# Attention: weigh and sum the key tiles in pairs on the tensor engine, and re-pace the interleaved peak-score units

A Trainium2 kernel in raw Bass, reviewed for correctness before it was run.

## The reference

~~~python
import numpy as np
import jax
import jax.numpy as jnp
def _softmax(x, axis=-1):
    return jax.nn.softmax(x, axis=axis)
def _gelu(x):
    return jax.nn.gelu(x, approximate=True)
def _silu(x):
    return jax.nn.silu(x)
def _sigmoid(x):
    return jax.nn.sigmoid(x)
def _layernorm(x, axis=-1, eps=1e-05):
    m = jnp.mean(x, axis=axis, keepdims=True)
    v = jnp.var(x, axis=axis, keepdims=True)
    return (x - m) / jnp.sqrt(v + eps)
def _scatter_add(tgt, idx, src, axis=0):
    return tgt.at[idx].add(src)
def _segment_sum(src, seg, n):
    return jax.ops.segment_sum(src, seg, n)
kernel_name = 'mk_pixart_seq_d2_seqx_r2_ecfdef'
def setup_inputs(seed: int=0):
    np.random.seed(seed)
    _w = jnp.asarray
    def _rec_inputs():
        import jax
        import jax.numpy as jnp
        _rk = jax.random.key(seed)
        x = -0.0003929 + 0.9999 * jax.random.normal(jax.random.fold_in(_rk, 1), (2, 2048, 512), jnp.float32)
        _lenS = 2048 - jax.random.randint(jax.random.fold_in(_rk, 7), (2,), 0, max(1, 2048 // 4) + 1, jnp.int32)
        _lenS2 = 77 - jax.random.randint(jax.random.fold_in(_rk, 8), (2,), 0, max(1, 77 // 4) + 1, jnp.int32)
        _ctx_1024P = jax.random.normal(jax.random.fold_in(_rk, 11), (2, 16, 512), jnp.float32)
        _ctx_1024c = jax.random.dirichlet(jax.random.fold_in(_rk, 511), 0.3 * jnp.ones((16,), jnp.float32), (2, 77))
        _ctx_1024t = jnp.einsum('bsk,bkd->bsd', _ctx_1024c, _ctx_1024P)
        _ctx_1024t = _ctx_1024t * jax.lax.rsqrt(jnp.mean(jnp.square(_ctx_1024t)) + 1e-12) * 0.953939
        ctx_1024 = -1.39393e-06 + 0.999914 * (_ctx_1024t + 0.3 * jax.random.normal(jax.random.fold_in(_rk, 611), (2, 77, 512), jnp.float32))
        cond_1024 = -0.00920427 + 1.00102 * jax.random.normal(jax.random.fold_in(_rk, 12), (2, 512), jnp.float32)
        return (x, ctx_1024, cond_1024)
    x, ctx_1024, cond_1024 = _rec_inputs()
    def _L0_xcond_setup():
        import jax, jax.numpy as jnp
        import numpy as np
        EPS = 1e-05
        def _ada_ln(x, c, W_ss, b_ss):
            mu = jnp.mean(x, axis=-1, keepdims=True)
            var = jnp.mean((x - mu) ** 2, axis=-1, keepdims=True)
            h = (x - mu) / jnp.sqrt(var + EPS)
            ss = jax.nn.silu(c) @ W_ss + b_ss
            scale, bias = jnp.split(ss, 2, axis=-1)
            return (1.0 + scale)[:, None, :] * h + bias[:, None, :]
        key = jax.random.key(seed)
        ks = jax.random.split(key, 12)
        B, Lq, Lkv, H = (8, 1024, 256, 512)
        s = 0.02
        return {'x_q': jax.random.normal(ks[0], (B, Lq, H), jnp.float32), 'x_kv': jax.random.normal(ks[1], (B, Lkv, H), jnp.float32), 't_vec': jax.random.normal(ks[2], (B, H), jnp.float32), 'Wq': jax.random.normal(ks[3], (H, H), jnp.float32) * s, 'bq': jnp.zeros((H,), jnp.float32), 'Wkv': jax.random.normal(ks[4], (H, 2 * H), jnp.float32) * s, 'bkv': jnp.zeros((2 * H,), jnp.float32), 'Wp': jax.random.normal(ks[5], (H, H), jnp.float32) * s, 'bp': jnp.zeros((H,), jnp.float32), 'Wss_q': jax.random.normal(ks[6], (H, 2 * H), jnp.float32) * s, 'bss_q': jnp.zeros((2 * H,), jnp.float32), 'Wss_kv': jax.random.normal(ks[7], (H, 2 * H), jnp.float32) * s, 'bss_kv': jnp.zeros((2 * H,), jnp.float32)}
    _L0_xcond_all = _L0_xcond_setup()
    _L0_xcond_in = {k: v for k, v in _L0_xcond_all.items() if k in ('Wq', 'bq', 'Wkv', 'bkv', 'Wp', 'bp', 'Wss_q', 'bss_q', 'Wss_kv', 'bss_kv')}
    del _L0_xcond_all
    def _L1_xcond_setup():
        import jax, jax.numpy as jnp
        import numpy as np
        EPS = 1e-06
        H = 16
        def layer_norm(x, gamma=None, beta=None):
            x32 = x.astype(jnp.float32)
            mu = jnp.mean(x32, axis=-1, keepdims=True)
            var = jnp.var(x32, axis=-1, keepdims=True)
            y = (x32 - mu) * jax.lax.rsqrt(var + EPS)
            if gamma is not None:
                y = y * gamma + beta
            return y.astype(x.dtype)
        def mha(q, k, v):
            B, Nq, C = q.shape
            d = C // H
            qh = q.reshape(B, Nq, H, d)
            kh = k.reshape(B, k.shape[1], H, d)
            vh = v.reshape(B, v.shape[1], H, d)
            scores = jnp.einsum('bqhd,bkhd->bhqk', qh, kh) / jnp.sqrt(jnp.asarray(d, q.dtype))
            attn = jax.nn.softmax(scores, axis=-1)
            out = jnp.einsum('bhqk,bkhd->bqhd', attn, vh)
            return out.reshape(B, Nq, C)
        key = jax.random.key(seed)
        ks = jax.random.split(key, 24)
        B, N, C, M, Cc = (4, 1024, 512, 512, 512)
        hid = 4 * C
        s = 0.02
        return {'x': jax.random.normal(ks[0], (B, N, C), jnp.float32), 'mod': jax.random.normal(ks[1], (B, C), jnp.float32), 'context': jax.random.normal(ks[2], (B, M, Cc), jnp.float32), 'ada_w': jax.random.normal(ks[3], (C, 6 * C), jnp.float32) * s, 'ada_b': jnp.zeros((6 * C,), jnp.float32), 'qkv_w': jax.random.normal(ks[4], (C, 3 * C), jnp.float32) * s, 'qkv_b': jnp.zeros((3 * C,), jnp.float32), 'self_o_w': jax.random.normal(ks[5], (C, C), jnp.float32) * s, 'self_o_b': jnp.zeros((C,), jnp.float32), 'norm2_g': jnp.ones((C,), jnp.float32), 'norm2_b': jnp.zeros((C,), jnp.float32), 'q_w': jax.random.normal(ks[6], (C, C), jnp.float32) * s, 'q_b': jnp.zeros((C,), jnp.float32), 'kv_w': jax.random.normal(ks[7], (Cc, 2 * C), jnp.float32) * s, 'kv_b': jnp.zeros((2 * C,), jnp.float32), 'cross_o_w': jax.random.normal(ks[8], (C, C), jnp.float32) * s, 'cross_o_b': jnp.zeros((C,), jnp.float32), 'mlp_w1': jax.random.normal(ks[9], (C, hid), jnp.float32) * s, 'mlp_b1': jnp.zeros((hid,), jnp.float32), 'mlp_w2': jax.random.normal(ks[10], (hid, C), jnp.float32) * s, 'mlp_b2': jnp.zeros((C,), jnp.float32)}
    _L1_xcond_all = _L1_xcond_setup()
    _L1_xcond_in = {k: v for k, v in _L1_xcond_all.items() if k in ('ada_w', 'ada_b', 'qkv_w', 'qkv_b', 'self_o_w', 'self_o_b', 'norm2_g', 'norm2_b', 'q_w', 'q_b', 'kv_w', 'kv_b', 'cross_o_w', 'cross_o_b', 'mlp_w1', 'mlp_b1', 'mlp_w2', 'mlp_b2')}
    del _L1_xcond_all
    return {'x': x, 'ctx_1024': ctx_1024, 'cond_1024': cond_1024, 'L0_xcond_Wq': _L0_xcond_in['Wq'], 'L0_xcond_bq': _L0_xcond_in['bq'], 'L0_xcond_Wkv': _L0_xcond_in['Wkv'], 'L0_xcond_bkv': _L0_xcond_in['bkv'], 'L0_xcond_Wp': _L0_xcond_in['Wp'], 'L0_xcond_bp': _L0_xcond_in['bp'], 'L0_xcond_Wss_q': _L0_xcond_in['Wss_q'], 'L0_xcond_bss_q': _L0_xcond_in['bss_q'], 'L0_xcond_Wss_kv': _L0_xcond_in['Wss_kv'], 'L0_xcond_bss_kv': _L0_xcond_in['bss_kv'], 'L1_xcond_ada_w': _L1_xcond_in['ada_w'], 'L1_xcond_ada_b': _L1_xcond_in['ada_b'], 'L1_xcond_qkv_w': _L1_xcond_in['qkv_w'], 'L1_xcond_qkv_b': _L1_xcond_in['qkv_b'], 'L1_xcond_self_o_w': _L1_xcond_in['self_o_w'], 'L1_xcond_self_o_b': _L1_xcond_in['self_o_b'], 'L1_xcond_norm2_g': _L1_xcond_in['norm2_g'], 'L1_xcond_norm2_b': _L1_xcond_in['norm2_b'], 'L1_xcond_q_w': _L1_xcond_in['q_w'], 'L1_xcond_q_b': _L1_xcond_in['q_b'], 'L1_xcond_kv_w': _L1_xcond_in['kv_w'], 'L1_xcond_kv_b': _L1_xcond_in['kv_b'], 'L1_xcond_cross_o_w': _L1_xcond_in['cross_o_w'], 'L1_xcond_cross_o_b': _L1_xcond_in['cross_o_b'], 'L1_xcond_mlp_w1': _L1_xcond_in['mlp_w1'], 'L1_xcond_mlp_b1': _L1_xcond_in['mlp_b1'], 'L1_xcond_mlp_w2': _L1_xcond_in['mlp_w2'], 'L1_xcond_mlp_b2': _L1_xcond_in['mlp_b2']}
def reference(x, ctx_1024, cond_1024, L0_xcond_Wq, L0_xcond_bq, L0_xcond_Wkv, L0_xcond_bkv, L0_xcond_Wp, L0_xcond_bp, L0_xcond_Wss_q, L0_xcond_bss_q, L0_xcond_Wss_kv, L0_xcond_bss_kv, L1_xcond_ada_w, L1_xcond_ada_b, L1_xcond_qkv_w, L1_xcond_qkv_b, L1_xcond_self_o_w, L1_xcond_self_o_b, L1_xcond_norm2_g, L1_xcond_norm2_b, L1_xcond_q_w, L1_xcond_q_b, L1_xcond_kv_w, L1_xcond_kv_b, L1_xcond_cross_o_w, L1_xcond_cross_o_b, L1_xcond_mlp_w1, L1_xcond_mlp_b1, L1_xcond_mlp_w2, L1_xcond_mlp_b2):
    import jax
    import jax.numpy as jnp
    def _L0_xcond_ref(x_q, x_kv, t_vec, Wq, bq, Wkv, bkv, Wp, bp, Wss_q, bss_q, Wss_kv, bss_kv):
        import jax, jax.numpy as jnp
        import numpy as np
        EPS = 1e-05
        def _ada_ln(x, c, W_ss, b_ss):
            mu = jnp.mean(x, axis=-1, keepdims=True)
            var = jnp.mean((x - mu) ** 2, axis=-1, keepdims=True)
            h = (x - mu) / jnp.sqrt(var + EPS)
            ss = jax.nn.silu(c) @ W_ss + b_ss
            scale, bias = jnp.split(ss, 2, axis=-1)
            return (1.0 + scale)[:, None, :] * h + bias[:, None, :]
        B, Lq, H = x_q.shape
        Lkv = x_kv.shape[1]
        nh = 16
        dh = H // nh
        xq = _ada_ln(x_q, t_vec, Wss_q, bss_q)
        xkv = _ada_ln(x_kv, t_vec, Wss_kv, bss_kv)
        q = (xq @ Wq + bq).reshape(B, Lq, nh, dh)
        kv = (xkv @ Wkv + bkv).reshape(B, Lkv, 2, nh, dh)
        k = kv[:, :, 0]
        v = kv[:, :, 1]
        scores = jnp.einsum('bqhd,bkhd->bhqk', q, k) / jnp.sqrt(jnp.float32(dh))
        attn = jax.nn.softmax(scores, axis=-1)
        out = jnp.einsum('bhqk,bkhd->bqhd', attn, v).reshape(B, Lq, H)
        return x_q + (out @ Wp + bp)
    def _L1_xcond_ref(x, mod, context, ada_w, ada_b, qkv_w, qkv_b, self_o_w, self_o_b, norm2_g, norm2_b, q_w, q_b, kv_w, kv_b, cross_o_w, cross_o_b, mlp_w1, mlp_b1, mlp_w2, mlp_b2):
        import jax, jax.numpy as jnp
        import numpy as np
        EPS = 1e-06
        H = 16
        def layer_norm(x, gamma=None, beta=None):
            x32 = x.astype(jnp.float32)
            mu = jnp.mean(x32, axis=-1, keepdims=True)
            var = jnp.var(x32, axis=-1, keepdims=True)
            y = (x32 - mu) * jax.lax.rsqrt(var + EPS)
            if gamma is not None:
                y = y * gamma + beta
            return y.astype(x.dtype)
        def mha(q, k, v):
            B, Nq, C = q.shape
            d = C // H
            qh = q.reshape(B, Nq, H, d)
            kh = k.reshape(B, k.shape[1], H, d)
            vh = v.reshape(B, v.shape[1], H, d)
            scores = jnp.einsum('bqhd,bkhd->bhqk', qh, kh) / jnp.sqrt(jnp.asarray(d, q.dtype))
            attn = jax.nn.softmax(scores, axis=-1)
            out = jnp.einsum('bhqk,bkhd->bqhd', attn, vh)
            return out.reshape(B, Nq, C)
        C = x.shape[-1]
        m = jax.nn.silu(mod) @ ada_w + ada_b
        shift_msa, scale_msa, gate_msa, shift_mlp, scale_mlp, gate_mlp = [c[:, None, :] for c in jnp.split(m, 6, axis=-1)]
        h = layer_norm(x)
        h = h * (1.0 + scale_msa) + shift_msa
        qkv = h @ qkv_w + qkv_b
        q, k, v = jnp.split(qkv, 3, axis=-1)
        h = mha(q, k, v) @ self_o_w + self_o_b
        x = x + h * gate_msa
        h = layer_norm(x, norm2_g, norm2_b)
        q = h @ q_w + q_b
        kv = context @ kv_w + kv_b
        k, v = jnp.split(kv, 2, axis=-1)
        h = mha(q, k, v) @ cross_o_w + cross_o_b
        x = x + h
        h = layer_norm(x)
        h = h * (1.0 + scale_mlp) + shift_mlp
        h = jax.nn.gelu(h @ mlp_w1 + mlp_b1) @ mlp_w2 + mlp_b2
        x = x + h * gate_mlp
        return x
    x = _L0_xcond_ref(x, ctx_1024, cond_1024, L0_xcond_Wq, L0_xcond_bq, L0_xcond_Wkv, L0_xcond_bkv, L0_xcond_Wp, L0_xcond_bp, L0_xcond_Wss_q, L0_xcond_bss_q, L0_xcond_Wss_kv, L0_xcond_bss_kv)
    x = _L1_xcond_ref(x, cond_1024, ctx_1024, L1_xcond_ada_w, L1_xcond_ada_b, L1_xcond_qkv_w, L1_xcond_qkv_b, L1_xcond_self_o_w, L1_xcond_self_o_b, L1_xcond_norm2_g, L1_xcond_norm2_b, L1_xcond_q_w, L1_xcond_q_b, L1_xcond_kv_w, L1_xcond_kv_b, L1_xcond_cross_o_w, L1_xcond_cross_o_b, L1_xcond_mlp_w1, L1_xcond_mlp_b1, L1_xcond_mlp_w2, L1_xcond_mlp_b2)
    return x
_drawn_inputs = setup_inputs
def setup_inputs(seed=0):
    import zlib
    import numpy as np
    out = dict(_drawn_inputs(seed))
    spreads = {'L0_xcond_bq': (0.0, 2.0),
     'L0_xcond_bkv': (0.0, 0.1),
     'L0_xcond_bp': (0.0, 0.1),
     'L0_xcond_bss_q': (0.0, 0.8),
     'L0_xcond_bss_kv': (0.0, 0.343),
     'L1_xcond_ada_b': (0.0, 0.1),
     'L1_xcond_qkv_b': (0.0, 0.606),
     'L1_xcond_self_o_b': (0.0, 0.28),
     'L1_xcond_norm2_g': (1.0, 0.6),
     'L1_xcond_norm2_b': (0.0, 0.8),
     'L1_xcond_q_b': (0.0, 2.0),
     'L1_xcond_kv_b': (0.0, 0.1),
     'L1_xcond_cross_o_b': (0.0, 0.1),
     'L1_xcond_mlp_b1': (0.0, 0.545),
     'L1_xcond_mlp_b2': (0.0, 0.276)}
    factors = {'L0_xcond_Wq': 6.137, 'L0_xcond_Wss_q': 8.0, 'L1_xcond_qkv_w': 2.687, 'L1_xcond_q_w': 6.68}
    for name, (base, spread) in spreads.items():
        noise = np.random.default_rng([zlib.crc32(name.encode()), seed]).standard_normal(out[name].shape)
        drawn = base * np.exp(spread * noise) if base else spread * noise
        out[name] = jnp.asarray(drawn.astype(out[name].dtype))
    for name, factor in factors.items():
        out[name] = (out[name] * factor).astype(out[name].dtype)
    return out
~~~

## The kernel before

This version passed the check below.

Parts that the change does not touch are left out, as marked.

~~~python
from contextlib import ExitStack
import numpy as np
import concourse.bass as bass
from concourse import mybir
F32 = mybir.dt.float32
F32R = mybir.dt.float32r
ALU = mybir.AluOpType
ACT = mybir.ActivationFunctionType
AX = mybir.AxisListType
P = 128
B, T, C = 2, 2048, 512
S = 77
HEADS, DH = 16, 32
HID = 4 * C
KT = C // P
HT = HID // P
W = 512
CHUNKS = T // W
TT = W // P
GH = P // DH
GROUPS = HEADS // GH
SCALE = DH ** -0.5
PARTS = [(0, 0), (0, 1), (1, 0)]
DMA = 16
MODS = (2 + 2 + 6 + 1) * KT
def channels(ap):
    return ap.rearrange("(t p) n -> p t n", p=P)
def column(ap):
    return ap.rearrange("(t p) -> p t", p=P)
def chunk_after(i, b):
    return (i, 1) if b == 0 else (i + 1, 0)
def conditioning(nc, d, mod, gates, kv):
    NS, NA = 2 * C // P, 6 * C // P
    with nc.cleanup_on_exit(), ExitStack() as ctx:
        sb = lambda n, s, t=F32: ctx.enter_context(nc.sbuf_tensor("cn_" + n, s, t))
        sem = lambda n: nc.alloc_semaphore("cn_" + n)
        ps = ctx.enter_context(nc.psum_tensor("cn_ps", [P, 8, W], F32))
# ... lines 38 to 68 left out
        SMALL = 15
        @block.sync
        def _(sp):
            with nc.allow_non_contiguous_dma(reason="short vectors, once"):
# ... lines 73 to 76 left out
                for o, n, name in ((0, NS, "L0_xcond_bss_q"), (NS, NS, "L0_xcond_bss_kv"), (2 * NS, NA, "L1_xcond_ada_b")):
                    sp.dma_start(bias[:, o:o + n], column(d[name])).then_inc(small_in, DMA)
                for a, name in enumerate(("L0_xcond_bkv", "L1_xcond_kv_b")):
                    sp.dma_start(kbias[:, a], column(d[name][0:C])).then_inc(small_in, DMA)
                    sp.dma_start(vbias[:, a], d[name][C:2 * C].partition_broadcast(S)).then_inc(small_in, DMA)
# ... lines 82 to 84 left out
                sp.dma_start(mod[:, 2 * NS + NA:2 * NS + NA + KT, 1], column(d["L1_xcond_norm2_b"])).then_inc(small_in, DMA)
            for a, name in enumerate(("L0_xcond_Wss_q", "L0_xcond_Wss_kv")):
                sp.dma_start(wss[:, a], channels(d[name])).then_inc(wss_in, DMA)
            for a, name in enumerate(("L0_xcond_Wkv", "L1_xcond_kv_w")):
                sp.dma_start(wkv[:, a], channels(d[name])).then_inc(wkv_in, DMA)
            sp.dma_start(ada[:], channels(d["L1_xcond_ada_w"])).then_inc(ada_in, DMA)
# ... lines 91 to 102 left out
        def _(pe):
# ... lines 104 to 120 left out
            pe.wait_ge(wkv_in, DMA * 2)
            for n, a in enumerate((1, 0)):
                pe.wait_ge(ctx_out, 1 if a == 1 else 1 + B)
                for b in range(B):
# ... lines 125 to 155 left out
        def _(act):
# ... lines 157 to 160 left out
            act.activation(rstd[:], mv[:, :, 1], ACT.Sqrt, bias=epst[:, 0:1]).then_inc(sqrt_done, 1)
            for n, a in enumerate((1, 0)):
                for b in range(B):
                    act.wait_ge(k_done, n * B + b + 1)
# ... lines 165 to 169 left out
        def _(dve):
# ... lines 171 to 202 left out
            for b in range(B):
# ... lines 204 to 206 left out
                ins.then_inc(ctx_out, 1)
            for n, a in enumerate((1, 0)):
                for b in range(B):
                    dve.wait_ge(v_done, n * B + b + 1)
# ... lines 211 to 227 left out
def chunk_pass(nc, d, name, x_in, x_out, o_in, w_out, b_out, gate, eps, scale, shift, projections, values, plain=None):
    NM = sum(KT for _ in projections)
    TILES = NM + (TT if values else 0)
    RING = 4
    OS = 2 if plain is not None else 1
    XC = 2 if gate is None else 0
    with nc.cleanup_on_exit(), ExitStack() as ctx:
        sb = lambda n, s, t=F32: ctx.enter_context(nc.sbuf_tensor(f"{name}_{n}", s, t))
        sem = lambda n: nc.alloc_semaphore(f"{name}_{n}")
        po = ctx.enter_context(nc.psum_tensor(name + "_po", [P, 2, W], F32))
        pt = ctx.enter_context(nc.psum_tensor(name + "_pt", [P, 2, W], F32))
        pp = ctx.enter_context(nc.psum_tensor(name + "_pp", [P, RING, W], F32))
        ident = sb("ident", [P, P])
        weights = ([w_out] if o_in is not None else []) + [w for w, _, _ in projections] + ([values[0]] if values else [])
        NWT = len(weights)
# ... lines 243 to 282 left out
        if o_in is not None:
            small.append((orow[:], b_out.partition_broadcast(P)))
        if gate is not None:
            small += [(grow[:, b], gate[b].partition_broadcast(P)) for b in range(B)]
        if values:
            small.append((vrow[:], values[1].partition_broadcast(P)))
        m = 0
        for _, bias, _ in projections:
            small.append((pbias[:, m:m + KT], column(bias)))
            m += KT
        N = CHUNKS * B
# ... lines 294 to 375 left out
        def _(pe):
            def split_matmul(out_ap, lhs, rhs):
                for t in range(KT):
                    for q, (pm, pw) in enumerate(PARTS):
                        mm = pe.matmul(out_ap, lhs(pw, t), rhs(pm, t), start=(t == 0 and q == 0),
                                       stop=(t == KT - 1 and q == 2))
                return mm
            def output_projection(i, b):
                n = 2 * i + b
# ... lines 385 to 398 left out
            def project(i, b):
                n = 2 * i + b
                pe.wait_ge(u_lo, n + 2)
                for t in range(TILES):
                    pe.wait_ge(proj_out, n * TILES + t + 1)
                    w = NWT - len(projections) - (1 if values else 0) + t // KT
                    if t < NM:
                        mm = split_matmul(pp[:, t % RING], lambda s, k: wparts[:, w, s, k, t % KT * P:(t % KT + 1) * P],
# ... lines 407 to 411 left out
            def superstep(i, b, left):
# ... lines 413 to 420 left out
                if left > 1 and o_in is not None and plain is None:
                    turn(*chunk_after(i, b))
            pe.wait_ge(small_in, DMA * len(small))
            if NWT:
                pe.wait_ge(w_lo, NWT if o_in is None else 1)
# ... lines 426 to 437 left out
        def _(act):
            def split_o(i, b):
                n = 2 * i + b
                act.wait_ge(o_loaded, DMA * (n + 1))
                if not isinstance(n, int) or n >= OS:
                    act.wait_ge(x_ready if gate is None else gated_done, (n - OS + 1) * TT + 2)
                act.activation(os_[:, b % OS, 0], o[:], ACT.Copy).then_inc(o_hi, 1)
# ... lines 445 to 547 left out
                    ins = dve.tensor_tensor(us[:, b, 1, t], u[:, t], us[:, b, 0, t].bitcast(F32), ALU.subtract)
                ins.then_inc(u_lo, 1)
            def superstep(i, b, left):
                if plain is not None and left > 2:
                    split_o(i + 1, b)
                if o_in is None and left > 1:
                    split_u(*chunk_after(i, b))
                if o_in is not None and left > 1:
                    normalise(*chunk_after(i, b))
                    if plain is None and left > 2:
                        split_o(i + 1, b)
                if o_in is None and left > 2:
                    normalise(i + 1, b)
                evacuate(i, b)
                if plain is not None:
                    split_u(i, b)
                if o_in is not None and plain is None and left > 1:
                    split_u(*chunk_after(i, b))
            dve.memset(epst[:], eps).then_inc(rows_ready, 1)
            dve.sem_inc(proj_out, RING)
            dve.sem_inc(u_lo, 1)
            if o_in is not None:
                dve.sem_inc(o_lo, 1)
                dve.sem_inc(gated_done if gate is not None else x_ready, 2)
                split_o(0, 0)
            for k in range(NWT):
                dve.wait_ge(w_hi, k + 1)
                dve.tensor_tensor(wparts[:, k, 1], stage[:, k % 2], wparts[:, k, 0].bitcast(F32), ALU.subtract).then_inc(w_lo, 1)
            normalise(0, 0, True)
            if plain is None:
                split_u(0, 0)
            if o_in is not None:
                split_o(0, 1)
            else:
                normalise(0, 1)
            with dve.Fori(0, CHUNKS - 1) as i:
                for b in range(B):
                    superstep(i, b, 3)
            for b in range(B):
                superstep(CHUNKS - 1, b, B - b)
        if o_in is not None:
            @block.gpsimd
            def _(pool):
                pool.wait_ge(small_in, DMA * len(small))
                if gate is not None:
                    for b in range(B):
                        ins = pool.tensor_tensor(brow[:, b], orow[:], grow[:, b], ALU.mult)
                    ins.then_inc(rows_done, 1)
                    pool.wait_ge(rows_done, 1)
                def add_bias(i, b):
                    row = orow[:] if gate is None else brow[:, b]
                    pool.wait_ge(x_in_s[b], DMA * (i + 1))
                    pool.tensor_tensor(x[:, b], x[:, b], row.unsqueeze(1).to_broadcast([P, TT, C]), ALU.add).then_inc(biased, 1)
                with pool.Fori(0, CHUNKS) as i:
                    for b in range(B):
                        add_bias(i, b)
def attention(nc, d, name, q_in, k_in, v_in, o_out, keys):
    NKT = -(-keys // P)
    KR = keys // NKT
    KC = -(-keys // W)
    KW = keys // KC
    KE = KW + KW % 2
    if KC > 1:
        UNITS = [(h, [qt], kc) for h in range(GH) for qt in range(TT) for kc in range(KC)]
    else:
        UNITS = [(h, list(range(TT)), 0) for h in range(GH)]
    U = len(UNITS)
    QR = 4
    ER = 4
    POOLED = [t for t in range(NKT - 2) if t % 3 != 2] if NKT > 2 else []
    ADDS = max(len(POOLED) - 1, 0)
    STEPS = B * GROUPS * CHUNKS
    BODY = 2 * CHUNKS
    TURN_KT = max(NKT - 3, 0)
    TURN = GH * (TURN_KT + 1)
    HEAD = 14 if NKT > 1 else U
    TILES = GH * NKT + 1
    RING = 3
    LATE = 1 if NKT > 1 else 2
    DIVIDE_AT = range(6, 14, 2) if NKT > 1 else range(4)
    SETUP = 3 + KW % 2
    with nc.cleanup_on_exit(), ExitStack() as ctx:
        sb = lambda n, s, t=F32: ctx.enter_context(nc.sbuf_tensor(f"{name}_{n}", s, t))
        sem = lambda n: nc.alloc_semaphore(f"{name}_{n}")
        sm = ctx.enter_context(nc.psum_tensor(name + "_sm", [P, RING, W], F32))
        st = ctx.enter_context(nc.psum_tensor(name + "_st", [P, RING, W], F32))
        acc = ctx.enter_context(nc.psum_tensor(name + "_acc", [P, 2, W], F32))
        ident = sb("ident", [P, P])
        mask = sb("mask", [P, GH])
        ones = sb("ones", [P, DH])
        q = sb("q", [P, QR, GH, W], F32R)
        k = sb("k", [P, 2, GH, KC * KE], F32R)
        v = sb("v", [P, 2, NKT, P])
        e = sb("e", [P, ER, GH, W])
        if POOLED:
            esum = sb("esum", [P, GH, W])
        peak = sb("peak", [P, U])
        top = sb("top", [P, GH * TT])
        neg_hi = sb("neg_hi", [P, GH * TT], F32R)
        neg = sb("neg", [P, TT, P])
        rows = sb("rows", [P, 2, W])
        sums = sb("sums", [P, 2, 2, W])
        den_t = sb("den_t", [P, W])
        inv = sb("inv", [P, W // DH])
        inv_b = sb("inv_b", [P, W])
        inv_t = sb("inv_t", [P, 2, W])
        o = sb("o", [P, 2, W])
        small_in, set_up, pool_set_up = sem("small_in"), sem("set_up"), sem("pool_set_up")
        q_loaded = [sem(f"q_loaded{r}") for r in range(QR)]
        rows_ready = [sem(f"rows_ready{r}") for r in range(QR)]
        k_loaded, v_loaded = [sem("k_loaded0"), sem("k_loaded1")], [sem("v_loaded0"), sem("v_loaded1")]
        unit_done, unit_read = sem("unit_done"), sem("unit_read")
        top_done, neg_done, neg_ready = sem("top_done"), sem("neg_done"), sem("neg_ready")
        score_done, score_read, tile_used, e_added = sem("score_done"), sem("score_read"), sem("tile_used"), sem("e_added")
        divided, acc_read, scaled = sem("divided"), sem("acc_read"), sem("scaled")
        o_stored = [sem("o_stored0"), sem("o_stored1")]
        passed = sem("passed")
        block = ctx.enter_context(nc.Block())
        def exists(i, j):
            return not isinstance(i, int) or 0 <= BODY * i + j < STEPS
        def place(kt, h):
            return GH * kt + h + (GH * kt + h >= TURN)
        def number(i, j, p):
            return (BODY * i + j) * TILES + p + (p < TURN or exists(i, j + 1))
        def turned(i, j):
            return number(i, j - 1, TURN) if j else 0
        def bank_free(engine, i, j, p):
            near = p < 2 or (TURN < p <= TURN + RING and not exists(i, j + 1))
            engine.wait_ge(score_read, number(i, j, p) + near)
        def bank_of_unit(j, u):
            return (j % BODY + u) % RING
        def units_of_step(i, j):
            units = [(j + 1, u) for u in range(HEAD, U)] + [(j + 2, u) for u in range(HEAD)]
            return [(m, u) for m, u in units if exists(i, m)]
        def run(engine, step, first, late):
            for j in range(first):
                step(0, j)
            with engine.Fori(0, STEPS // BODY - 1) as i:
                for j in range(first, BODY + first):
                    step(i, j)
            for j in range(first, BODY + late):
                step(STEPS // BODY - 1, j)
        @block.sync
        def _(sp):
            for dst, src in ((ident[:], d["ident"]), (mask[:], d["mask"])):
                sp.dma_start(dst, src).then_inc(small_in, DMA)
            for s in o_stored:
                sp.sem_inc(s, DMA)
            def load_q(i, j):
                for row, part in enumerate((0, 0, 1)):
                    src = q_in[part].rearrange("b (g h r) t -> (b g) r h t", g=GROUPS, h=GH)
                    sp.dma_start(q[row * DH:(row + 1) * DH, j % QR].bitcast(F32),
                                 src[2 * i + j // CHUNKS, :, :, j % CHUNKS * W:(j % CHUNKS + 1) * W]
                                 ).then_inc(q_loaded[j % QR], DMA)
            def load_k(i, g):
                for row, part in enumerate((0, 1, 0)):
                    src = k_in[part].rearrange("b (g h r) t -> (b g) r h t", g=GROUPS, h=GH)
                    sp.dma_start(k[row * DH:(row + 1) * DH, g % 2, :, 0:keys].bitcast(F32),
                                 src[2 * i + g]).then_inc(k_loaded[g % 2], DMA)
            def load_v(i, g):
                sp.dma_start(v[0:KR, g % 2], v_in[(i + g // 2) // 2, :, bass.ds(((i + g // 2) % 2 * 2 + g % 2) * P, P)].rearrange("(t p) c -> p t c", p=KR)
                             ).then_inc(v_loaded[g % 2], DMA)
            def spread_rows(i, j):
                sp.wait_ge(score_read, turned(i, j) + 3)
                sp.dma_start(q[3 * DH:P, j % QR].bitcast(F32), rows[3 * DH:P, j % 2].unsqueeze(1).to_broadcast([DH, GH, W])
                             ).then_inc(rows_ready[j % QR], DMA)
            def store_o(i, j):
                sp.wait_ge(scaled, BODY * i + j + 3)
                sp.sem_inc(passed, 1)
                dst = o_out.rearrange("b (g p) t -> (b g) p t", p=P)
                sp.dma_start(dst[2 * i + j // CHUNKS, :, j % CHUNKS * W:(j % CHUNKS + 1) * W],
                             o[:, j % 2]).then_inc(o_stored[j % 2], DMA)
            def step(i, j):
                if exists(i, j - 1) and exists(i, j + QR - 1):
                    sp.wait_ge(score_done, (BODY * i + j) * TILES + 1)
                    sp.sem_inc(passed, 1)
                if exists(i, j + QR - 1):
                    load_q(i, j + QR - 1)
                if j % CHUNKS == 0 and exists(i, j + CHUNKS):
                    load_k(i, j // CHUNKS + 1)
                    if exists(i, j - 1):
                        sp.wait_ge(tile_used, (BODY * i + j) * NKT + ER)
                        sp.sem_inc(passed, 1)
                    load_v(i, j // CHUNKS + 1)
                if exists(i, j - LATE - 1):
                    store_o(i, j - LATE - 1)
                if exists(i, j + 1):
                    spread_rows(i, j + 1)
            load_q(0, 0)
            load_k(0, 0)
            load_v(0, 0)
            for j in range(1, QR - 1):
                load_q(0, j)
            spread_rows(0, 0)
            run(sp, step, LATE + 1, LATE + 1)
            for s in o_stored:
                sp.wait_ge(s, DMA * (STEPS // 2 + 1))
        @block.tensor
        def _(pe):
            def score_unit(i, j, u):
                n, g = BODY * i + j, j // CHUNKS
                h, tiles, kc = UNITS[u]
                if u == 0:
                    pe.wait_ge(q_loaded[j % QR], 3 * DMA * (BODY // QR * i + j // QR + 1))
                    if j % CHUNKS == 0:
                        pe.wait_ge(k_loaded[g % 2], 3 * DMA * (i + g // 2 + 1))
                pe.wait_ge(unit_read, n * U + u + (j % BODY == 0 and u < 2))
                for x, qt in enumerate(tiles):
                    mm = pe.matmul(sm[:, bank_of_unit(j, u), x * KE:(x + 1) * KE], q[0:3 * DH, j % QR, h, qt * P:(qt + 1) * P],
                                   k[0:3 * DH, g % 2, h, kc * KE:(kc + 1) * KE], start=True, stop=True)
                mm.then_inc(unit_done, 1)
            def turn_peaks(i, j):
                pe.wait_ge(neg_ready, 2 * (BODY * i + j + 1))
                if j:
                    bank_free(pe, i, j - 1, TURN)
                for qt in range(TT):
                    mm = pe.transpose(st[:, TURN % RING if j else 0, qt * P:(qt + 1) * P], neg[:, qt], ident[:])
                mm.then_inc(score_done, 1)
            def score_tile(i, j, kt, h):
                g = j // CHUNKS
                if kt == 0 and h == 0:
                    pe.wait_ge(rows_ready[j % QR], DMA * (BODY // QR * i + j // QR + 1))
                    if j % CHUNKS == 0:
                        pe.wait_ge(pool_set_up, 1)
                bank_free(pe, i, j, place(kt, h))
                pe.matmul(st[0:KR, place(kt, h) % RING], k[:, g % 2, h, kt * P:kt * P + KR],
                          q[:, j % QR, h], start=True, stop=True).then_inc(score_done, 1)
            def weigh(i, j, kt):
                n, g = BODY * i + j, j // CHUNKS
                if kt == 0:
                    pe.wait_ge(acc_read, n + 1)
                    if j % CHUNKS == 0:
                        pe.wait_ge(v_loaded[g % 2], DMA * (i + g // 2 + 1))
                pe.wait_ge(score_read, number(i, j, place(kt, GH - 1)) + 3)
                for h in range(GH):
                    rows = slice(h * DH, (h + 1) * DH)
                    mm = pe.matmul(acc[rows, 0], v[0:KR, g % 2, kt, rows], e[0:KR, (j * NKT + kt) % ER, h],
                                   start=(kt == 0), stop=(kt == NKT - 1), tile_position=(0, h * DH))
                if kt in POOLED:
                    mm.then_inc(tile_used, 1)
            def add_up(i, j, kt):
                if kt in POOLED:
                    return
                first = min(t for t in range(NKT) if t not in POOLED)
                operands = [e[0:KR, (j * NKT + kt) % ER]]
                if POOLED and kt == NKT - 1:
                    pe.wait_ge(e_added, (BODY * i + j + 1) * ADDS)
                    operands.append(esum)
                for x, operand in enumerate(operands):
                    for h in range(GH):
                        mm = pe.matmul(acc[h * DH:(h + 1) * DH, 1], ones[0:KR], operand[:, h], start=(kt == first),
                                       stop=(kt == NKT - 1 and x == len(operands) - 1), tile_position=(0, h * DH))
                mm.then_inc(tile_used, 1)
            def step(i, j):
                turn = exists(i, j + 1)
                total = NKT * 8 + (NKT - len(POOLED) + (NKT > 1)) * 4
                units = units_of_step(i, j)
                given, weight = 0, 0
                for kt in range(NKT):
                    parts = [(1, score_tile, (i, j, kt, h)) for h in range(GH)] if exists(i, j) else []
                    w = (i, j, kt - 1) if kt else (i, j - 1, NKT - 1)
                    if exists(w[0], w[1]) and (kt == 0 or exists(i, j)):
                        products = [(4, weigh, w), ((w[2] not in POOLED) * (4 + 4 * (w[2] == NKT - 1 > 0)), add_up, w)]
                        parts = parts[:2] + products[:1] + parts[2:] + products[1:] if NKT > 1 else products + parts
                    if kt == TURN_KT and turn:
                        parts.append((0, turn_peaks, (i, j + 1)))
                    for part_weight, part, where in parts:
                        part(*where)
                        weight += part_weight
                        while given < len(units) and given * total <= (weight - 1) * U:
                            score_unit(i, *units[given])
                            given += 1
                for m, u in units[given:]:
                    score_unit(i, m, u)
            pe.sem_inc(tile_used, ER)
            pe.wait_ge(small_in, 2 * DMA)
            pe.wait_ge(set_up, SETUP)
            for u in range(U):
                score_unit(0, 0, u)
            turn_peaks(0, 0)
            for u in range(HEAD):
                score_unit(0, 1, u)
            run(pe, step, LATE, 1)
        @block.scalar
        def _(act):
            def take_rows(i, j):
                if exists(i, j - 2):
                    act.wait_ge(rows_ready[(j - 2) % QR], DMA * (BODY // QR * i + (j - 2) // QR + 1))
                act.wait_ge(score_done, turned(i, j) + 1)
                act.activation(rows[3 * DH:P, j % 2], st[3 * DH:P, TURN % RING if j else 0], ACT.Copy).then_inc(score_read, 1)
            def exponentials(i, j, kt):
                n = BODY * i + j
                act.wait_ge(tile_used, n * NKT + kt + 1)
                before = (kt - ER) % NKT
                if before in POOLED and (kt >= ER or exists(i, j - 1)):
                    act.wait_ge(e_added, (n - (kt < ER)) * ADDS + max(POOLED.index(before), 1))
                for h in range(GH):
                    act.wait_ge(score_done, number(i, j, place(kt, h)) + 1)
                    act.activation(e[0:KR, (j * NKT + kt) % ER, h], st[0:KR, place(kt, h) % RING], ACT.Exp,
                                   scale=SCALE).then_inc(score_read, 1)
            def fetch_sums(i, j):
                n = BODY * i + j
                act.wait_ge(tile_used, (n + 1) * NKT + ER)
                act.wait_ge(scaled, n + 1)
                act.activation(sums[:, j % 2], acc[:], ACT.Copy).then_inc(acc_read, 1)
            def step(i, j):
                if NKT == 1 and exists(i, j - 1):
                    fetch_sums(i, j - 1)
                for kt in range(NKT):
                    if exists(i, j):
                        exponentials(i, j, kt)
                    if NKT > 1 and kt == 0 and exists(i, j - 1):
                        fetch_sums(i, j - 1)
                    if kt == TURN_KT and exists(i, j + 1):
                        take_rows(i, j + 1)
            act.sem_inc(score_read, 2)
            act.sem_inc(acc_read, 1)
            act.wait_ge(set_up, SETUP)
            take_rows(0, 0)
            run(act, step, LATE, 1)
        @block.vector
        def _(dve):
            def peak_of_unit(i, j, u):
                h, tiles, _ = UNITS[u]
                if u == 0 and exists(i, j - 1):
                    dve.wait_ge(neg_ready, 2 * (BODY * i + j))
                dve.wait_ge(unit_done, (BODY * i + j) * U + u + 1)
                src = sm[:, bank_of_unit(j, u), 0:len(tiles) * KE].rearrange("p (x k) -> p x k", k=KE)[:, :, 0:KW]
                dst = peak[:, u:u + 1] if KC > 1 else top[:, h * TT:(h + 1) * TT]
                dve.tensor_reduce(dst, src, AX.X, ALU.max).then_inc(unit_read, 1)
            def minus_peaks(i, j):
                n = BODY * i + j
                dve.wait_ge(unit_read, (n + 1) * U + 2)
                if KC > 1:
                    dve.tensor_reduce(top[:], peak[:].rearrange("p (x c) -> p x c", c=KC), AX.X, ALU.max).then_inc(top_done, 1)
                    dve.wait_ge(top_done, n + 1)
                dve.tensor_scalar(neg_hi[:], top[:], -1.0, None, ALU.mult).then_inc(neg_done, 1)
                dve.wait_ge(neg_done, n + 1)
                if exists(i, j - 1):
                    dve.wait_ge(score_done, turned(i, j - 1) + 1)
                by_head = lambda ap: ap.rearrange("p (h t) -> p h t", t=TT)
                parts = neg[:, :, 3 * DH:3 * DH + 2 * GH].rearrange("p t (h s) -> p h t s", s=2)
                dve.tensor_copy(parts[:, :, :, 0], by_head(neg_hi[:].bitcast(F32))).then_inc(neg_ready, 1)
                dve.scalar_tensor_tensor(out=parts[:, :, :, 1], in0=by_head(top[:]), scalar=-1.0, in1=by_head(neg_hi[:].bitcast(F32)),
                                         op0=ALU.mult, op1=ALU.subtract).then_inc(neg_ready, 1)
            def divide(i, j, part):
                n = BODY * i + j
                if part == 0:
                    dve.wait_ge(acc_read, n + 2)
                    ins = dve.transpose(den_t[:], sums[:, j % 2, 1])
                else:
                    dve.wait_ge(divided, 4 * n + part)
                if part == 1:
                    ins = dve.reciprocal(inv[:], den_t[:].rearrange("p (c r) -> p c r", r=DH)[:, :, 0])
                if part == 2:
                    ins = dve.tensor_copy(inv_b[:].rearrange("p (c r) -> p c r", r=DH), inv[:].unsqueeze(2).to_broadcast([P, W // DH, DH]))
                if part == 3:
                    dve.wait_ge(scaled, n + 1)
                    ins = dve.transpose(inv_t[:, j % 2], inv_b[:])
                ins.then_inc(divided, 1)
            def step(i, j):
                units = units_of_step(i, j)
                for x in range(U):
                    if x < len(units):
                        m, u = units[x]
                        peak_of_unit(i, m, u)
                        if u == U - 1:
                            minus_peaks(i, m)
                    if x in DIVIDE_AT and exists(i, j - LATE):
                        divide(i, j - LATE, DIVIDE_AT.index(x))
            dve.sem_inc(unit_read, 2)
            dve.memset(ones[:], 1.0).then_inc(set_up, 1)
            dve.memset(neg[:], 0.0).then_inc(set_up, 1)
            if KE > KW:
                dve.memset(k[0:3 * DH, :, :, keys:].bitcast(F32), 0.0).then_inc(set_up, 1)
            dve.wait_ge(small_in, 2 * DMA)
            dve.tensor_copy(k[3 * DH:P, 0], mask[3 * DH:P].unsqueeze(2).to_broadcast([DH, GH, KC * KE])).then_inc(set_up, 1)
            dve.wait_ge(set_up, SETUP)
            for m, u in [(0, u) for u in range(U)] + [(1, u) for u in range(HEAD)]:
# ... lines 927 to 931 left out
        def _(pool):
            def add(i, j, x):
                n, slot = BODY * i + j, lambda x: (j * NKT + POOLED[x]) % ER
                pool.wait_ge(score_read, number(i, j, place(POOLED[x], GH - 1)) + 3)
                if x > 1:
                    pool.wait_ge(e_added, n * ADDS + x - 1)
                elif exists(i, j - 1):
                    pool.wait_ge(tile_used, n * NKT + ER)
                pool.tensor_tensor(esum[:], e[:, slot(0)] if x == 1 else esum[:], e[:, slot(x)], ALU.add).then_inc(e_added, 1)
            def scale(i, j):
                n = BODY * i + j
                pool.wait_ge(o_stored[j % 2], DMA * (BODY // 2 * i + j // 2 + 1))
                pool.wait_ge(divided, 4 * (n + 1))
                pool.tensor_tensor(o[:, j % 2], sums[:, j % 2, 0], inv_t[:, j % 2], ALU.mult).then_inc(scaled, 1)
            def step(i, j):
                if POOLED and exists(i, j):
                    for x in range(1, 3):
                        add(i, j, x)
                if exists(i, j - LATE):
                    scale(i, j - LATE)
                if POOLED and exists(i, j):
                    for x in range(3, len(POOLED)):
                        add(i, j, x)
            pool.sem_inc(scaled, 2)
            pool.wait_ge(small_in, 2 * DMA)
            pool.tensor_copy(k[3 * DH:P, 1], mask[3 * DH:P].unsqueeze(2).to_broadcast([DH, GH, KC * KE])).then_inc(pool_set_up, 1)
            run(pool, step, LATE, LATE)
def mlp(nc, d, u_in, x_in, gate, out):
    with nc.cleanup_on_exit(), ExitStack() as ctx:
        sb = lambda n, s, t=F32: ctx.enter_context(nc.sbuf_tensor("mlp_" + n, s, t))
        sem = lambda n: nc.alloc_semaphore("mlp_" + n)
        ph = ctx.enter_context(nc.psum_tensor("mlp_ph", [P, 4, W], F32))
        py = ctx.enter_context(nc.psum_tensor("mlp_py", [P, TT, W], F32))
# ... lines 965 to 984 left out
        NP = len(pieces)
        SMALL = 1 + 2 * B
        @block.sync
        def _(sp):
# ... lines 989 to 991 left out
            for b in range(B):
                sp.dma_start(brow[:, b], d["L1_xcond_mlp_b2"].partition_broadcast(P)).then_inc(small_in, DMA)
                sp.dma_start(grow[:, b], gate[b].partition_broadcast(P)).then_inc(small_in, DMA)
            for k, (src, _) in enumerate(pieces):
                if k >= 2:
                    sp.wait_ge(w_lo, k - 1)
# ... lines 998 to 1022 left out
        def _(pe):
            def hidden(i, b, m):
# ... lines 1025 to 1028 left out
                for t in range(KT):
                    for s, (pm, pw) in enumerate(PARTS):
                        mm = pe.matmul(ph[:, m % 4], w1[:, pw, t, m * P:(m + 1) * P], us[:, b, pm, t],
                                       start=(t == 0 and s == 0), stop=(t == KT - 1 and s == 2))
                mm.then_inc(hidden_done, 1)
            def output(i, b, m):
# ... lines 1035 to 1038 left out
                for tt in range(TT):
                    for s, (pm, pw) in enumerate(PARTS):
                        mm = pe.matmul(py[:, tt], gs[:, m % 2, pw, tt * P:(tt + 1) * P], w2[:, pm, m],
                                       start=(m == 0 and s == 0), stop=(m == HT - 1 and s == 2))
# ... lines 1043 to 1053 left out
        def _(act):
            act.sem_inc(gelu_done, 4)
            for k, (_, dst) in enumerate(pieces):
                act.wait_ge(stage_in[k % 2], DMA * (k // 2 + 1))
                act.activation(dst[:, 0], stages[k % 2], ACT.Copy).then_inc(w_hi, 1)
# ... lines 1059 to 1068 left out
        def _(dve):
            dve.sem_inc(y_read, 1)
            for k, (_, dst) in enumerate(pieces):
                dve.wait_ge(w_hi, k + 1)
                dve.tensor_tensor(dst[:, 1], stages[k % 2], dst[:, 0].bitcast(F32), ALU.subtract).then_inc(w_lo, 1)
# ... lines 1074 to 1098 left out
def build(nc, d, out):
    def dram(name, shape, t=F32):
        return nc.dram_tensor("s_" + name, shape, t, kind="Internal").ap()
# ... lines 1102 to 1107 left out
    with nc.sbuf_tensor("mod", [P, MODS, B], F32) as mod:
        def vector_of(tile):
            return lambda b, t: mod[:, tile + t, b:b + 1]
        w = lambda name, c: d[name][:, c * C:(c + 1) * C]
        vec = lambda name, c: d[name][c * C:(c + 1) * C]
# ... lines 1113 to 1127 left out
def kernel(**inputs):
# ... lines 1129 to 1132 left out
    arrays["in_ident"] = np.eye(P, dtype=np.float32)
    arrays["in_mask"] = np.zeros((P, GH), np.float32)
    for h in range(GH):
        arrays["in_mask"][3 * DH + 2 * h:3 * DH + 2 * h + 2, h] = 1.0
    d = {k[3:]: nc.dram_tensor(k, a.shape, mybir.dt.from_np(a.dtype), kind="ExternalInput").ap() for k, a in arrays.items()}
    out = nc.dram_tensor("out", (B, T, C), F32, kind="ExternalOutput").ap()
    build(nc, d, out)
    r = run_bass_kernel_spmd(nc, [arrays], core_ids=[0])
    return r.results[0]["out"]
~~~

## The change

In the long-key attention, the value products and the denominator sums now run over two key tiles at a time, so the tensor engine switches less often between score matmuls and column-tiled products. `tile_used` is raised once per pair by the pair's length. The peak-score units that fill the gaps are handed out at most `AT_ONCE` per part, so a heavier part does not release a long burst of them. The short-key attention keeps groups of one and should behave as before.

~~~diff
--- before.py
+++ after.py
@@ -619,8 +619,10 @@
     STEPS = B * GROUPS * CHUNKS
     BODY = 2 * CHUNKS
     TURN_KT = max(NKT - 3, 0)
     TURN = GH * (TURN_KT + 1)
+    GROUP = 2 if NKT > 1 else 1
+    AT_ONCE = 2 if NKT > 1 else 4
     HEAD = 14 if NKT > 1 else U
     TILES = GH * NKT + 1
     RING = 3
     LATE = 1 if NKT > 1 else 2
@@ -771,53 +773,56 @@
                         pe.wait_ge(pool_set_up, 1)
                 bank_free(pe, i, j, place(kt, h))
                 pe.matmul(st[0:KR, place(kt, h) % RING], k[:, g % 2, h, kt * P:kt * P + KR],
                           q[:, j % QR, h], start=True, stop=True).then_inc(score_done, 1)
-            def weigh(i, j, kt):
+            def weigh(i, j, tiles):
                 n, g = BODY * i + j, j // CHUNKS
-                if kt == 0:
+                if tiles[0] == 0:
                     pe.wait_ge(acc_read, n + 1)
                     if j % CHUNKS == 0:
                         pe.wait_ge(v_loaded[g % 2], DMA * (i + g // 2 + 1))
-                pe.wait_ge(score_read, number(i, j, place(kt, GH - 1)) + 3)
-                for h in range(GH):
-                    rows = slice(h * DH, (h + 1) * DH)
-                    mm = pe.matmul(acc[rows, 0], v[0:KR, g % 2, kt, rows], e[0:KR, (j * NKT + kt) % ER, h],
-                                   start=(kt == 0), stop=(kt == NKT - 1), tile_position=(0, h * DH))
-                if kt in POOLED:
-                    mm.then_inc(tile_used, 1)
-            def add_up(i, j, kt):
-                if kt in POOLED:
-                    return
+                for kt in tiles:
+                    pe.wait_ge(score_read, number(i, j, place(kt, GH - 1)) + 3)
+                    for h in range(GH):
+                        rows = slice(h * DH, (h + 1) * DH)
+                        mm = pe.matmul(acc[rows, 0], v[0:KR, g % 2, kt, rows], e[0:KR, (j * NKT + kt) % ER, h],
+                                       start=(kt == 0), stop=(kt == NKT - 1), tile_position=(0, h * DH))
+                if all(kt in POOLED for kt in tiles):
+                    mm.then_inc(tile_used, len(tiles))
+            def add_up(i, j, tiles):
                 first = min(t for t in range(NKT) if t not in POOLED)
-                operands = [e[0:KR, (j * NKT + kt) % ER]]
-                if POOLED and kt == NKT - 1:
+                operands = [(kt, e[0:KR, (j * NKT + kt) % ER]) for kt in tiles if kt not in POOLED]
+                if POOLED and NKT - 1 in tiles:
                     pe.wait_ge(e_added, (BODY * i + j + 1) * ADDS)
-                    operands.append(esum)
-                for x, operand in enumerate(operands):
+                    operands.append((NKT, esum))
+                for kt, operand in operands:
                     for h in range(GH):
                         mm = pe.matmul(acc[h * DH:(h + 1) * DH, 1], ones[0:KR], operand[:, h], start=(kt == first),
-                                       stop=(kt == NKT - 1 and x == len(operands) - 1), tile_position=(0, h * DH))
-                mm.then_inc(tile_used, 1)
+                                       stop=(kt == NKT - (not POOLED)), tile_position=(0, h * DH))
+                if operands:
+                    mm.then_inc(tile_used, len(tiles))
             def step(i, j):
                 turn = exists(i, j + 1)
                 total = NKT * 8 + (NKT - len(POOLED) + (NKT > 1)) * 4
                 units = units_of_step(i, j)
                 given, weight = 0, 0
                 for kt in range(NKT):
                     parts = [(1, score_tile, (i, j, kt, h)) for h in range(GH)] if exists(i, j) else []
-                    w = (i, j, kt - 1) if kt else (i, j - 1, NKT - 1)
-                    if exists(w[0], w[1]) and (kt == 0 or exists(i, j)):
-                        products = [(4, weigh, w), ((w[2] not in POOLED) * (4 + 4 * (w[2] == NKT - 1 > 0)), add_up, w)]
+                    w = (i, j, kt) if kt else (i, j - 1, NKT)
+                    if exists(w[0], w[1]) and (kt == 0 or exists(i, j)) and kt % GROUP == 0:
+                        tiles = list(range(w[2] - GROUP, w[2]))
+                        sums = sum(t not in POOLED for t in tiles) + (w[2] == NKT > 1)
+                        products = [(4 * GROUP, weigh, (w[0], w[1], tiles)), (4 * sums, add_up, (w[0], w[1], tiles))]
                         parts = parts[:2] + products[:1] + parts[2:] + products[1:] if NKT > 1 else products + parts
                     if kt == TURN_KT and turn:
                         parts.append((0, turn_peaks, (i, j + 1)))
                     for part_weight, part, where in parts:
                         part(*where)
                         weight += part_weight
-                        while given < len(units) and given * total <= (weight - 1) * U:
-                            score_unit(i, *units[given])
-                            given += 1
+                        for _ in range(AT_ONCE):
+                            if given < len(units) and given * total <= (weight - 1) * U:
+                                score_unit(i, *units[given])
+                                given += 1
                 for m, u in units[given:]:
                     score_unit(i, m, u)
             pe.sem_inc(tile_used, ER)
             pe.wait_ge(small_in, 2 * DMA)
~~~

## The check

The check is the build for the chip, then a run in the instruction-level simulator with its race detector on. The run must end, and the outputs must be finite and agree with the reference within bounds. The ways it can end:

A. it passes
B. a data race: two accesses to the same memory (SBUF, PSUM or DRAM) that nothing orders, a PSUM bank conflict among them
C. a semaphore race: a wait that different increments can meet, or an increment or clear that is not ordered with a wait and can change what the wait sees
D. deadlock or hang: instructions wait on each other for ever, whether the build finds the cycle, the simulator stops, or the run times out
E. NaN or inf turns up in an output or on the way
F. wrong values: finite, but they differ from the reference by more than the check allows
G. a read of memory that was never written or still holds another tile's data, or an access out of bounds
H. the build refuses the kernel: no space, an operand or instruction that the hardware rules do not allow, or a check of the builder such as low-precision accumulation
I. the chip stops the program with an error

## The review, before the run

Constants, assuming the self-attention call passes `keys = T = 2048` (the call is not shown): NKT=16, KC=4, U=64, HEAD=14, TURN_KT=13, TILES=65. POOLED = {0,1,3,4,6,7,9,10,12,13}, so tiles 2, 5, 8, 11, 14 and 15 are summed directly. ADDS=9, GROUP=2, AT_ONCE=2.

**`tile_used` counts: safe.** Pairs (0,1), (6,7) and (12,13) increment by 2 in `weigh`; the other five increment by 2 in `add_up`. That gives 16 per step, as before. An all-pooled pair has empty `operands` and skips the second increment.

**`e` ring (ER=4): safe.** ACT's exponential of tile kt needs tile kt-4 used. For even kt, the pair (kt-4, kt-3) finishes in PE iteration kt-2. For odd kt, the pair (kt-5, kt-4) finishes in iteration kt-3. Both come before PE needs that exponential. GpSimd's reads of `e` are still guarded by the unchanged `e_added` wait.

**`esum` and `acc`: safe.** The add for (14,15) still waits `e_added` for `(n+1)*ADDS`. The first add of the next step still waits `tile_used >= n*NKT + ER`. `start` falls on tile 2 in bank 1. `stop` falls on `esum`, because `NKT - (not POOLED)` is 16 and `esum` is tagged `NKT`.

**77 keys: safe.** NKT=1, GROUP=1, U=4 and AT_ONCE=4. The part weights stay 4 and 4, `stop` is `kt == 0`, and the cap never binds. The schedule is the old one.

**Builder.** A matmul with `then_inc(tile_used, 2)` is new in the shown code. It is a small doubt.

**Pacing of the peak units: least trusted.** `turn_peaks(i, j+1)` sits at the end of kt=13 and waits `neg_ready >= 2*(BODY*i + j + 2)`. VectorE raises that only in `minus_peaks(j+1)`, after reading unit 63 of step j+1. `units_of_step` lists units 14..63 of step j+1 first. PE must therefore have issued 50 units of the list before it reaches `turn_peaks`. Nothing in the code states this; it rests only on `given * total <= (weight - 1) * U`, with total = 128 + 7*4 = 156.

In a steady step, kt=0 carries the products of the previous step's (14,15), with weights 8 and 12. The weight after the scores of kt=13 is 140. The bound is 139*64/156 = 57.0, so 58 units are allowed. Tracing the AT_ONCE cap part by part, it catches up at the light score parts, and 58 are indeed given. That is enough.

The first step, `step(0, 0)`, is different. `exists(0, -1)` is false, so kt=0 has no products. The weight after each kt is:
- kt 0: 4; kt 1: 8
- kt 2, pair (0,1): 20; kt 3: 24
- kt 4, pair (2,3): 40; kt 5: 44
- kt 6, pair (4,5): 60; kt 7: 64
- kt 8, pair (6,7): 76; kt 9: 80
- kt 10, pair (8,9): 96; kt 11: 100
- kt 12, pair (10,11): 116; kt 13: 120

At 120 the bound is 119*64 = 7616. Handing out with given=48 passes, since 48*156 = 7488. With given=49 it fails, since 49*156 = 7644. Exactly 49 units are out, ending at unit (1,62).

`turn_peaks(0, 1)` then runs as the next part and waits `neg_ready >= 4`. VectorE waits in `peak_of_unit(0, 1, 63)` for `unit_done >= 128`. PE would issue unit (1,63) only after `turn_peaks`. Neither can move.

The old version weighed tile 12 before this point, inside kt=13. Its weight was 14*4 + 13*4 + 4*4 = 124, the bound 123*64/156 = 50.5, and 51 units were out: one to spare. Pairing defers tile 12's weight of 4 to kt=14 and loses that margin. AT_ONCE is not the cause; the uncapped loop would also stop at 49.

No other engine can release the wait, since `neg_ready` is incremented only in `minus_peaks`. The path is static Python, so it happens on every run. The pass before it and the 77-key attention behave as they did, so no earlier race or bad value is expected.

Chances: A 3%, B 1%, C 1%, D 92%, E 0.5%, F 0.5%, G 0.5%, H 1%, I 0.5%.

Forecast: D

## The result

The version deadlocked.

~~~text
DeadlockException: Deadlock detected!
simulate(): machine quiescent with 9 timeline(s) still parked — deadlock:
  core 0 I-14920: parked on SemWait { wait: SyncWait { sync_type: semaphore, id: 120, ant_name: Some("a2_score_done"), wait_mode: sem_ge_imm, wait_value: Some(58), wait_reg: None }, receive_overhead_ns: 8 }
  core 0 I-14923: parked on DeviceAcquire { device: Engine { engine: Activation, component: WAIT_STAGE }, role: OTHER, parts: DeviceParts { mask: 65535, mode: 0 } }
  core 0 I-19136: parked on SemWait { wait: SyncWait { sync_type: semaphore, id: 115, ant_name: Some("a2_unit_done"), wait_mode: sem_ge_imm, wait_value: Some(128), wait_reg: None }, receive_overhead_ns: 7 }
  core 0 I-19138: parked on DeviceAcquire { device: Engine { engine: DVE, component: WAIT_STAGE }, role: OTHER, parts: DeviceParts { mask: 65535, mode: 0 } }
  core 0 I-19140: parked on DeviceAcquire { device: Engine { engine: DVE, component: WAIT_STAGE }, role: OTHER, parts: DeviceParts { mask: 65535, mode: 0 } }
  core 0 I-19142: parked on DeviceAcquire { device: Engine { engine: DVE, component: WAIT_STAGE }, role: OTHER, parts: DeviceParts { mask: 65535, mode: 0 } }
  core 0 I-30094: parked on SemWait { wait: SyncWait { sync_type: semaphore, id: 121, ant_name: Some("a2_score_read"), wait_mode: sem_ge_reg, wait_value: None, wait_reg: Some("Pool_tmp_22432") }, receive_overhead_ns: 8 }
  core 0 I-6250: parked on SemWait { wait: SyncWait { sync_type: semaphore, id: 121, ant_name: Some("a2_score_read"), wait_mode: sem_ge_imm, wait_value: Some(60), wait_reg: None }, receive_overhead_ns: 0 }
  core 0 I-7060: parked on SemWait { wait: SyncWait { sync_type: semaphore, id: 119, ant_name: Some("a2_neg_ready"), wait_mode: sem_ge_imm, wait_value: Some(4), wait_reg: None }, receive_overhead_ns: 12 }
  Core 0: PE waits for DVE, DVE waits for PE.
  The program has branches, so an instruction said to be still to come may never run.
  Core 0: PE is stuck at I-7060 (EventSemaphore, just before kernel.py:766): a2_neg_ready (Sem119) is 2 and must be >= 4. DVE I-19143 (TensorCopy, kernel.py:895) would add 1, but comes 4 instructions after I-19136, where DVE is stuck; 29 more instructions would add to it.
  Core 0: DVE is stuck at I-19136 (TensorReduce, kernel.py:882): a2_unit_done (Sem115) is 127 and must be >= 128. PE I-7068 (Matmult, kernel.py:758) would add 1, but comes 6 instructions after I-7060, where PE is stuck; 896 more instructions would add to it.
[cut]
~~~

## The repair

A later version passed the same check. Against the failing version:

~~~diff
--- before.py
+++ after.py
@@ -810,18 +810,21 @@
                     w = (i, j, kt) if kt else (i, j - 1, NKT)
                     if exists(w[0], w[1]) and (kt == 0 or exists(i, j)) and kt % GROUP == 0:
                         tiles = list(range(w[2] - GROUP, w[2]))
                         sums = sum(t not in POOLED for t in tiles) + (w[2] == NKT > 1)
                         products = [(4 * GROUP, weigh, (w[0], w[1], tiles)), (4 * sums, add_up, (w[0], w[1], tiles))]
                         parts = parts[:2] + products[:1] + parts[2:] + products[1:] if NKT > 1 else products + parts
                     if kt == TURN_KT and turn:
                         parts.append((0, turn_peaks, (i, j + 1)))
                     for part_weight, part, where in parts:
+                        while part == turn_peaks and given < len(units) and units[given][0] == j + 1:
+                            score_unit(i, *units[given])
+                            given += 1
                         part(*where)
                         weight += part_weight
                         for _ in range(AT_ONCE):
                             if given < len(units) and given * total <= (weight - 1) * U:
                                 score_unit(i, *units[given])
                                 given += 1
                 for m, u in units[given:]:
                     score_unit(i, m, u)
             pe.sem_inc(tile_used, ER)
~~~

## Why

The stuck program is the 2048-key attention. With NKT=16 and U=64, `turned(0, 1) + 1` is 58 and two steps of units make 128. Both numbers stand in the tool's message.

**What must hold.** On PE, `parts.append((0, turn_peaks, (i, j + 1)))` puts `turn_peaks(0, 1)` last in tile 13 of `step(0, 0)`. It waits `neg_ready` for `2 * (BODY * i + j + 1)`, which is 4. VectorE raises `neg_ready` from 2 only in `minus_peaks(0, 1)`, which follows its read of unit 63 of step 1. PE must therefore issue units 14 to 63 of step 1, the first 50 entries of `units`, before `turn_peaks`. No line says so. The order rests on the pacing test `given * total <= (weight - 1) * U`, with `total` 156.

**The arithmetic.** `step(0, 0)` has no products at tile 0, because `exists(0, -1)` is false.

- After the change, pairs are weighed only where `kt % GROUP == 0`, so pair (12,13) waits for tile 14. After the score tiles of tile 13, the weight is 56 for scores, 48 for six pairs and 16 for tiles 2, 5, 8 and 11, which is 120. The bound is 119·64 = 7616. Entry 48 passes (7488) and entry 49 does not (7644), so 49 units are out.
- Before the change, tile 12 was weighed inside tile 13. The weight was 124 and the bound 7872. Entry 50 passed (7800), so 51 units were out, one more than needed.

**Order of events.** In PE's code order, unit 62 of step 1 comes first, then the wait in `turn_peaks(0, 1)`, then unit 63. In VectorE's code order, the read of unit 63 comes first, then the copy that raises `neg_ready`.

PE stops at I-7060 with `neg_ready` at 2. VectorE stops at I-19136 with `unit_done` at 127, which is 64 for step 0 and 63 for step 1. The matmul that would raise it, I-7068, comes six instructions behind PE's wait. The TensorCopy that would raise `neg_ready`, I-19143, comes behind VectorE's wait.

The other engines are held up by this cycle. ACT's wait for `score_done` 58 is `take_rows(0, 1)`, which needs the transposes of `turn_peaks(0, 1)`. The wait for `score_read` 60 is SP's `spread_rows(0, 1)`, `turned(0, 1) + 3`. GpSimd waits on `score_read` too, with its value in a register.

**The repair.** The three added lines are the whole repair. Before `turn_peaks`, `while part == turn_peaks and given < len(units) and units[given][0] == j + 1:` issues every remaining unit of the next step.

In `step(0, 0)` that is unit 63 alone, and the loop then meets an entry of step 2 and stops. VectorE can read the unit, `minus_peaks(0, 1)` runs, and `neg_ready` reaches 4. This is a cure: the needed order is now stated in the code and no longer depends on the weights. The repaired version passed the same check.

In the 77-key attention HEAD equals U, so every entry belongs to step `j + 2` and the loop does nothing. In a steady step the 20 of weight at tile 0 lifts the bound to 58 units, so by this count it does nothing there either.

**What is not to blame.** The repair leaves `AT_ONCE`, the pair increments of `tile_used` and the `start` and `stop` flags as they were. The bound allows only 49 units with or without the cap, though the change without the cap was not run. The evidence does not show whether pairing or the cap made the kernel faster.

## On a chip

A chip would hang as well (not run there): the two waits are in the program itself, and each engine's release sits behind its own wait in program order. The Trainium skill, "Debugging Trainium Hangs", lists an unsatisfiable set of semaphore waits among the usual causes of a hang, and the run would end in an execution timeout.

## The review in hindsight

The review was right in letter and in place. The deciding step was to ask what `turn_peaks` needs from PE itself, which gave 50 units, and then to count the first step apart from the steady one: "`exists(0, -1)` is false, so kt=0 has no products". Its forecast of "Exactly 49 units are out, ending at unit (1,62)" matches the tool's `unit_done` of 127 against 128, and its `neg_ready >= 4` matches too.

Comparing with the old weight of 124 and 51 units showed why the earlier version passed with one unit to spare. It also cleared `AT_ONCE` by noting that the bound, not the cap, stops at 49.

One small gap: for the steady step it says that under the cap "58 are indeed given" without writing out the trace. The forecast did not depend on it.

## What to carry to other kernels

When a change regroups work in a kernel that paces one instruction stream by weights, list every wait in that stream that another engine can meet only after earlier work from the same stream, and count whether that work is still issued first. Count the first trip on its own: here it lacked the previous step's products, and a margin of one unit became a shortfall of one. Where such an order is needed, write it as an explicit condition before the wait, as the repair does, and do not leave it to a pacing formula.
